# A change to a kernel

A Trainium2 kernel in raw Bass. Each change is traced through the code before it is run; then its result is given, and at the end why.

## The kernel

This version passes the check below.

~~~python
import concourse.bass as bass
from concourse import mybir
from contextlib import ExitStack
P = 128
def rectangles(n):
    room = -(-n * (n - 1) // 2 // P) * P
    for rows in range(n, 0, -1):
        found, j1, at = [], n, 0
        while j1 > 1:
            for r in range(min(rows, j1 - 1), 0, -1):
                rest = (j1 - r) * (j1 - r - 1) // 2
                left, step = j1 - r - 1, max(r - 1, 1)
                least = (left // step) * step * (step - 1) // 2
                if at + r * (j1 - 1) + rest + least <= room:
                    break
            found.append((j1 - r, j1, at))
            at += r * (j1 - 1)
            j1 -= r
        if at <= room:
            return found, room
    raise ValueError(n)
def chunk_rows(n_rows):
    return max(r for r in range(1, P + 1) if n_rows % r == 0)
def dlrm_tower(nc, cold_ids, hot_ids, dense, cold, hot, w_dense, w_pairs, b1, w2, b2, w3, out):
    fp32, fp32r, int32 = mybir.dt.float32, mybir.dt.float32r, mybir.dt.int32
    ACT, ALU = mybir.ActivationFunctionType, mybir.AluOpType
    B, D = dense.shape
    HOT = len(hot)
    N = 1 + len(cold) + HOT
    NC = 1 + len(cold)
    H1, H2 = w2.shape[1] * P, w2.shape[2]
    M1, M2 = H1 // P, H2 // P
    TILES = B // P
    SIDES = 2
    STEPS = TILES // SIDES
    SB = SIDES * P
    RECTANGLES, PLACES = rectangles(N)
    C = PLACES // P
    Q = 4
    GROUPS = [range(q, min(q + Q, NC)) for q in range(0, NC, Q)]
    S = 32
    R = chunk_rows(hot[0].shape[0])
    CH = [t.shape[0] // R for t in hot]
    assert all(t.shape[0] % R == 0 for t in hot)
    OH = 3
    PER_VISIT = 512 // SB
    LOTS = [range(h, min(h + PER_VISIT, HOT)) for h in range(0, HOT, PER_VISIT)]
    NT = 3
    VISITS = [("T", side, q) for side in range(SIDES) for q in range(len(GROUPS))] \
        + [("hot", 0, m) for m in range(len(LOTS))]
    per_step = [len(range(k, len(VISITS), NT)) for k in range(NT)]
    before_loop = [0] * NT
    for n in range(len(VISITS) - len(LOTS), len(VISITS)):
        before_loop[n % NT] += 1
    def visit(i, what, side, q):
        n = VISITS.index((what, side, q))
        return n % NT, i * per_step[n % NT] + (before_loop[n % NT] + n // NT)
    def filled(i, side, q):
        n = VISITS.index(("T", side, q))
        return n % NT, i * len(range(n % NT, SIDES * len(GROUPS), NT)) + (n // NT + 1)
    def on_scalar(q):
        return q % 2 == 0
    ctx = ExitStack()
    with ctx:
        def sb(name, shape, dt=fp32):
            return ctx.enter_context(nc.sbuf_tensor(name, shape, dt))
        def pb(name):
            return ctx.enter_context(nc.psum_tensor(name, [P, 512], fp32))
        def sem(name):
            return ctx.enter_context(nc.semaphore(name))
        idx = [sb(f"idx{s}", [P, NC - 1], int32) for s in range(SIDES)]
        rows = [sb(f"rows{s}", [P, NC, D]) for s in range(SIDES)]
        featT = [sb(f"featT{s}", [P, P * N + S]) for s in range(SIDES)]
        square = sb("square", [P, N - 1, S])
        pairs = sb("pairs", [P, PLACES])
        pairsT = [sb(f"pairsT_{x}", [P, C, SB], fp32r) for x in ("high", "low")]
        denseT = [sb(f"denseT_{x}", [P, SB], fp32r) for x in ("high", "low")]
        hid1 = sb("hid1", [P, M1, SB])
        hid2 = sb("hid2", [P, M2, SB])
        y_row = sb("y_row", [1, B])
        ident = sb("ident", [P, P])
        row_no_int = sb("row_no_int", [P, max(CH)], int32)
        row_no = sb("row_no", [P, max(CH)])
        ids_wide = sb("ids_wide", [P, HOT, SB], int32)
        onehot = [sb(f"onehot{o}", [P, max(CH), SB], fp32r) for o in range(OH)]
        table = [[sb(f"table{h}_{x}", [P, CH[h], D], fp32r) for x in ("high", "low")] for h in range(HOT)]
        wd = [sb(f"wd_{x}", [P, H1], fp32r) for x in ("high", "low")]
        wp = [sb(f"wp_{x}", [P, C, H1], fp32r) for x in ("high", "low")]
        STAGE = max(2 * H1, max(CH) * D)
        stage = [sb(f"stage{s}", [P, STAGE]) for s in range(2)]
        wd_sum = sb("wd_sum", [P, H1])
        w2s = sb("w2s", [P, M1, H2])
        w3s = sb("w3s", [P, M2])
        b1s = sb("b1s", [P, M1])
        b2s = sb("b2s", [P, M2])
        bankT = [pb(f"bankT{k}") for k in range(NT)]
        gram = ctx.enter_context(nc.psum_tensor("gram", [P, S, S], fp32))
        bankZ = pb("bankZ")
        bankH = [pb(f"bankH{k}") for k in range(2)]
        idx_loaded = [sem(f"idx_loaded{s}") for s in range(SIDES)]
        gathers_begun = sem("gathers_begun")
        dense_loaded = [sem(f"dense_loaded{s}") for s in range(SIDES)]
        rows_loaded = [[sem(f"rows_loaded{s}_{q}") for q in range(len(GROUPS))] for s in range(SIDES)]
        rows_used = [sem(f"rows_used{s}") for s in range(SIDES)]
        bankT_full = [sem(f"bankT_full{k}") for k in range(NT)]
        bankT_free = [sem(f"bankT_free{k}") for k in range(NT)]
        ident_zero = sem("ident_zero")
        ident_ready = sem("ident_ready")
        row_no_counted = sem("row_no_counted")
        row_no_ready = sem("row_no_ready")
        slack_ready = sem("slack_ready")
        small_loaded = sem("small_loaded")
        staged = [sem(f"staged{s}") for s in range(2)]
        wd_summed = sem("wd_summed")
        high_ready = sem("high_ready")
        split_ready = sem("split_ready")
        ids_wide_loaded = sem("ids_wide_loaded")
        onehot_ready = sem("onehot_ready")
        onehot_used = sem("onehot_used")
        gram_full = sem("gram_full")
        square_ready = sem("square_ready")
        pairs_ready = sem("pairs_ready")
        bankZ_full = sem("bankZ_full")
        pairsT_high_ready = sem("pairsT_high_ready")
        pairsT_ready = sem("pairsT_ready")
        denseT_ready = sem("denseT_ready")
        bankH_full = [sem(f"bankH_full{k}") for k in range(2)]
        hid1_ready = sem("hid1_ready")
        hid2_ready = sem("hid2_ready")
        y_taken = sem("y_taken")
        y_stored = sem("y_stored")
        ids_t = cold_ids.rearrange("(t p) f -> t p f", p=P)
        dense_t = dense.rearrange("(t p) d -> t p d", p=P)
        def staged_view(n, parts, width):
            return stage[n % 2][0:parts, 0:width]
        SPLITS = []
        for h in range(HOT):
            SPLITS.append((hot[h].rearrange("(c p) d -> p c d", p=R),
                           staged_view(len(SPLITS), R, CH[h] * D).rearrange("p (c d) -> p c d", d=D),
                           [table[h][x][0:R, :, :] for x in range(2)]))
        TABLES_SPLIT = len(SPLITS)
        for c in range(0, C, 2):
            m = min(2, C - c)
            SPLITS.append((w_pairs[:, c:c + m, :],
                           staged_view(len(SPLITS), P, m * H1).rearrange("p (c h) -> p c h", h=H1),
                           [wp[x][:, c:c + m, :] for x in range(2)]))
        DENSE_STAGE = len(SPLITS)
        dense_parts = stage[DENSE_STAGE % 2][:, 0:2 * H1].rearrange("p (a h) -> p a h", a=2)
        block = ctx.enter_context(nc.Block())
        def by_sample(side):
            return featT[side][:, 0:P * N].rearrange("p (b n) -> p b n", n=N)
        def wait(eng, semaphore, value):
            if not isinstance(value, int) or value > 0:
                eng.wait_ge(semaphore, value)
        @block.sync
        def _(sp):
            def load_tile(i, side):
                t = i * SIDES + side
                sp.dma_start(idx[side][:, :], ids_t[bass.ds(t, 1), :, :].rearrange("a p f -> p (a f)"))\
                  .then_inc(idx_loaded[side], 16)
                sp.dma_start(rows[side][:, 0, :], dense_t[bass.ds(t, 1), :, :].rearrange("a p d -> p (a d)"))\
                  .then_inc(dense_loaded[side], 16)
            def load_ids_wide(i):
                sp.dma_start(ids_wide[:, :, :], hot_ids[:, bass.ds(i * SB, SB)].partition_broadcast(P))\
                  .then_inc(ids_wide_loaded, 16)
            load_tile(0, 0)
            load_tile(0, 1)
            load_ids_wide(0)
            with sp.Fori(0, STEPS - 1) as i:
                sp.wait_ge(onehot_ready, (i + 1) * HOT)
                load_ids_wide(i + 1)
                for side in range(SIDES):
                    sp.wait_ge(rows_used[side], i + 1)
                    load_tile(i + 1, side)
            sp.wait_ge(y_taken, STEPS + 1)
            sp.dma_start(out.rearrange("b a -> a b"), y_row[:, :]).then_inc(y_stored, 16)
            sp.wait_ge(y_stored, 16)
        @block.gpsimd
        def _(pool):
            nc.gpsimd.memset(ident[:, :], 0.0).then_inc(ident_zero, 1)
            nc.gpsimd.iota(row_no_int[:, :], [[R, max(CH)]], base=0, channel_multiplier=1).then_inc(row_no_counted, 1)
            pool.wait_ge(ident_zero, 1)
            nc.gpsimd.affine_select(out=ident[:, :], in_=ident[:, :], compare_op=ALU.not_equal, fill=1.0,
                                    base=0, pattern=[[-1, P]], channel_multiplier=1).then_inc(ident_ready, 1)
            with pool.Fori(0, STEPS) as i:
                for side in range(SIDES):
                    pool.wait_ge(idx_loaded[side], i * 16 + 16)
                    nc.gpsimd.sem_inc(gathers_begun, 1)
                    for q, group in enumerate(GROUPS):
                        for slot in group:
                            if slot:
                                f = slot - 1
                                nc.gpsimd.indirect_dma_start(
                                    rows[side][:, slot, :], None, cold[f][:, :],
                                    bass.IndirectOffsetOnAxis(ap=idx[side][:, f:f + 1], axis=0),
                                ).then_inc(rows_loaded[side][q], 16)
        @block.tensor
        def _(pe):
            def hot_rows(i, m):
                k, before = visit(i, "hot", 0, m)
                wait(pe, bankT_free[k], before)
                for h in LOTS[m]:
                    pe.wait_ge(onehot_ready, (i + 1) * HOT + (h + 1))
                    o = bankT[k][:, (h - LOTS[m][0]) * SB:(h - LOTS[m][0] + 1) * SB]
                    hot1 = onehot[h % OH]
                    for c in range(CH[h]):
                        for x in range(2):
                            last = nc.tensor.matmul(o, table[h][x][0:R, c, :], hot1[0:R, c, :],
                                                    start=c == x == 0, stop=c == CH[h] - 1 and x == 1)
                    last.then_inc(onehot_used, 1)
            def transpose_group(i, side, q):
                k, before = visit(i, "T", side, q)
                gathered = len([slot for slot in GROUPS[q] if slot])
                pe.wait_ge(rows_loaded[side][q], i * (16 * gathered) + 16 * gathered)
                if q == 0:
                    pe.wait_ge(dense_loaded[side], i * 16 + 16)
                wait(pe, bankT_free[k], before)
                for n, slot in enumerate(GROUPS[q]):
                    last = nc.tensor.transpose(bankT[k][:, n * P:(n + 1) * P], rows[side][:, slot, :], ident[:, :])
                last.then_inc(bankT_full[k], 1)
            def products(i, side):
                upto = VISITS.index(("T", side, len(GROUPS) - 1))
                for k in range(NT):
                    pe.wait_ge(bankT_free[k], i * per_step[k] + (before_loop[k] + len(range(k, upto + 1, NT))))
                x = featT[side]
                for g in range(S):
                    for a in range(P // S):
                        at = (a * S + g) * N
                        last = nc.tensor.matmul(gram[a * S:(a + 1) * S, g, 0:N - 1], x[:, at:at + S],
                                                x[:, at + 1:at + N], start=True, stop=True)
                        if g == a == 0:
                            last.then_inc(rows_used[side], 1)
                last.then_inc(gram_full, 1)
            def transpose_pairs(i, side):
                pe.wait_ge(pairs_ready, i * SIDES + (side + 1))
                if side:
                    pe.wait_ge(pairsT_ready, i * SIDES + side)
                for c in range(C):
                    last = nc.tensor.transpose(bankZ[:, c * P:(c + 1) * P], pairs[:, c * P:(c + 1) * P], ident[:, :])
                last.then_inc(bankZ_full, 1)
            def layer1(i, half):
                for m in (2 * half, 2 * half + 1):
                    o = bankH[half][:, (m % 2) * SB:(m % 2 + 1) * SB]
                    w = slice(m * P, (m + 1) * P)
                    blocks = [([wd[x][:, w] for x in range(2)], [denseT[x][:, :] for x in range(2)])]
                    blocks += [([wp[x][:, c, w] for x in range(2)], [pairsT[x][:, c, :] for x in range(2)])
                               for c in range(C)]
                    for n, (weight, value) in enumerate(blocks):
                        nc.tensor.matmul(o, weight[0], value[0], start=n == 0, stop=False)
                        nc.tensor.matmul(o, weight[0], value[1], start=False, stop=False)
                        last = nc.tensor.matmul(o, weight[1], value[0], start=False, stop=n == C)
                last.then_inc(bankH_full[half], 1)
            def layer2(i):
                pe.wait_ge(hid1_ready, i * 2 + 2)
                for m in range(M2):
                    for c in range(M1):
                        last = nc.tensor.matmul(bankH[0][:, m * SB:(m + 1) * SB], w2s[:, c, m * P:(m + 1) * P],
                                                hid1[:, c, :], start=c == 0, stop=c == M1 - 1)
                last.then_inc(bankH_full[0], 1)
            def layer3(i):
                pe.wait_ge(hid2_ready, i + 1)
                for c in range(M2):
                    last = nc.tensor.matmul(bankH[1][0:1, 0:SB], w3s[:, c:c + 1], hid2[:, c, :],
                                            start=c == 0, stop=c == M2 - 1)
                last.then_inc(bankH_full[1], 1)
            def step(i, with_hot):
                def fill(m):
                    if with_hot and m < len(LOTS):
                        hot_rows(i, m)
                for q in range(len(GROUPS)):
                    transpose_group(i, 0, q)
                products(i, 0)
                transpose_group(i, 1, 0)
                transpose_group(i, 1, 1)
                transpose_pairs(i, 0)
                for q in range(2, len(GROUPS)):
                    transpose_group(i, 1, q)
                products(i, 1)
                fill(0)
                transpose_pairs(i, 1)
                fill(1)
                pe.wait_ge(denseT_ready, i * SIDES + SIDES)
                pe.wait_ge(pairsT_ready, i * SIDES + SIDES)
                layer1(i, 0)
                pe.wait_ge(y_taken, i + 1)
                layer1(i, 1)
                fill(2)
                layer2(i)
                for m in range(3, len(LOTS)):
                    fill(m)
                layer3(i)
            for side in range(SIDES):
                pe.wait_ge(slack_ready, side + 1)
            pe.wait_ge(split_ready, TABLES_SPLIT)
            for m in range(len(LOTS)):
                hot_rows(-1, m)
            pe.wait_ge(ident_ready, 1)
            pe.wait_ge(split_ready, len(SPLITS) + 1)
            pe.wait_ge(small_loaded, 4 * 16)
            with pe.Fori(0, STEPS - 1) as i:
                step(i, True)
            step(STEPS - 1, False)
        def copy_group(i, eng, copy, side, q):
            k, count = filled(i, side, q)
            eng.wait_ge(bankT_full[k], count)
            group = GROUPS[q]
            src = bankT[k][:, 0:len(group) * P].rearrange("p (n b) -> p n b", b=P)
            if q == 0:
                copy(denseT[0][:, side * P:(side + 1) * P], src[:, 0, :])
            dst = by_sample(side)[:, :, group[0]:group[-1] + 1].rearrange("p b n -> p n b")
            copy(dst, src).then_inc(bankT_free[k], 1)
        @block.scalar
        def _(act):
            nc.scalar.sem_inc(y_taken, 1)
            for dst, src in ((w2s[:, :, :], w2), (w3s[:, :], w3), (b1s[:, :], b1), (b2s[:, :], b2)):
                act.dma_start(dst, src).then_inc(small_loaded, 16)
            for n in range(DENSE_STAGE + 1):
                wait(act, split_ready, n - 1)
                view, src = (SPLITS[n][1], SPLITS[n][0]) if n < DENSE_STAGE else (dense_parts, w_dense)
                act.dma_start(view, src).then_inc(staged[n % 2], 16)
            def copy_hot(i, m):
                k, _ = visit(i, "hot", 0, m)
                act.wait_ge(onehot_used, (i + 1) * HOT + (LOTS[m][-1] + 1))
                lot, first = LOTS[m], NC + LOTS[m][0]
                src = bankT[k][:, 0:len(lot) * SB].rearrange("p (n s b) -> p n s b", s=SIDES, b=P)
                for side in range(SIDES):
                    last = nc.scalar.copy(by_sample(side)[:, :, first:first + len(lot)].rearrange("p b n -> p n b"),
                                          src[:, :, side, :])
                last.then_inc(bankT_free[k], 1)
            def pairs_high(i, side):
                act.wait_ge(bankZ_full, i * SIDES + (side + 1))
                nc.scalar.copy(pairsT[0][:, :, side * P:(side + 1) * P],
                               bankZ[:, 0:C * P].rearrange("p (c b) -> p c b", b=P)).then_inc(pairsT_high_ready, 1)
            def hidden1(i, half):
                act.wait_ge(bankH_full[half], i * 2 + 1)
                for m in (2 * half, 2 * half + 1):
                    last = nc.scalar.activation(hid1[:, m, :], bankH[half][:, (m % 2) * SB:(m % 2 + 1) * SB],
                                                ACT.Relu, bias=b1s[:, m:m + 1])
                last.then_inc(hid1_ready, 1)
            def step(i, with_hot):
                def fill(m):
                    if with_hot and m < len(LOTS):
                        copy_hot(i, m)
                for side in range(SIDES):
                    for q in range(len(GROUPS)):
                        if on_scalar(q):
                            copy_group(i, act, nc.scalar.copy, side, q)
                        if side == 1 and q == 1:
                            pairs_high(i, 0)
                fill(0)
                pairs_high(i, 1)
                fill(1)
                hidden1(i, 0)
                hidden1(i, 1)
                fill(2)
                act.wait_ge(bankH_full[0], i * 2 + 2)
                for m in range(M2):
                    last = nc.scalar.activation(hid2[:, m, :], bankH[0][:, m * SB:(m + 1) * SB],
                                                ACT.Relu, bias=b2s[:, m:m + 1])
                last.then_inc(hid2_ready, 1)
                for m in range(3, len(LOTS)):
                    fill(m)
                act.wait_ge(bankH_full[1], i * 2 + 2)
                nc.scalar.copy(y_row[:, bass.ds(i * SB, SB)], bankH[1][0:1, 0:SB]).then_inc(y_taken, 1)
            for m in range(len(LOTS)):
                copy_hot(-1, m)
            act.wait_ge(small_loaded, 4 * 16)
            with act.Fori(0, STEPS - 1) as i:
                step(i, True)
            step(STEPS - 1, False)
        @block.vector
        def _(dve):
            def split(n, source, parts):
                nc.vector.tensor_copy(parts[0], source).then_inc(high_ready, 1)
                dve.wait_ge(high_ready, n + 1)
                return nc.vector.tensor_tensor(parts[1], source, parts[0].bitcast(fp32), ALU.subtract)
            def onehots(i, h):
                if h == 0:
                    dve.wait_ge(ids_wide_loaded, i * 16 + 32)
                wait(dve, onehot_used, (i + 1) * HOT + (h - OH + 1))
                for c in range(CH[h]):
                    last = nc.vector.tensor_scalar(onehot[h % OH][0:R, c, :], ids_wide[0:R, h, :],
                                                   row_no[0:R, c:c + 1], None, ALU.is_equal)
                last.then_inc(onehot_ready, 1)
            def dense_low(i, side):
                k, before = visit(i, "T", side, 0)
                dve.wait_ge(bankT_free[k], before + 1)
                mine = slice(side * P, (side + 1) * P)
                nc.vector.tensor_tensor(denseT[1][:, mine], by_sample(side)[:, :, 0],
                                        denseT[0][:, mine].bitcast(fp32), ALU.subtract).then_inc(denseT_ready, 1)
            def triangle(i, side):
                dve.wait_ge(gram_full, i * SIDES + (side + 1))
                nc.vector.transpose(square[:, :, :], gram[:, :, 0:N - 1].rearrange("p g j -> p j g"))\
                  .then_inc(square_ready, 1)
                dve.wait_ge(square_ready, i * SIDES + (side + 1))
                for j0, j1, at in RECTANGLES:
                    width = j1 - 1
                    last = nc.vector.tensor_copy(
                        pairs[:, at:at + (j1 - j0) * width].rearrange("p (j i) -> p j i", i=width),
                        square[:, j0 - 1:j1 - 1, 0:width])
                last.then_inc(pairs_ready, 1)
            def pairs_low(i, side):
                dve.wait_ge(pairsT_high_ready, i * SIDES + (side + 1))
                mine = slice(side * P, (side + 1) * P)
                nc.vector.tensor_tensor(pairsT[1][:, :, mine], bankZ[:, 0:C * P].rearrange("p (c b) -> p c b", b=P),
                                        pairsT[0][:, :, mine].bitcast(fp32), ALU.subtract).then_inc(pairsT_ready, 1)
            def step(i, with_hot):
                def make(h):
                    if with_hot and h < HOT:
                        onehots(i, h)
                for side in range(SIDES):
                    dense_low(i, side)
                    for q in range(len(GROUPS)):
                        if not on_scalar(q):
                            copy_group(i, dve, nc.vector.tensor_copy, side, q)
                        if side == 1 and q == 1:
                            pairs_low(i, 0)
                    if side == 1:
                        for h in range(OH):
                            make(h)
                    triangle(i, side)
                make(OH)
                pairs_low(i, 1)
                for h in range(OH + 1, HOT):
                    make(h)
            for side in range(SIDES):
                nc.vector.memset(featT[side][:, P * N:P * N + S], 0.0).then_inc(slack_ready, 1)
            dve.wait_ge(row_no_counted, 1)
            nc.vector.tensor_copy(row_no[:, :], row_no_int[:, :]).then_inc(row_no_ready, 1)
            for n, (_, view, parts) in enumerate(SPLITS):
                dve.wait_ge(staged[n % 2], (n // 2 + 1) * 16)
                split(n, view, parts).then_inc(split_ready, 1)
            dve.wait_ge(staged[DENSE_STAGE % 2], (DENSE_STAGE // 2 + 1) * 16)
            nc.vector.tensor_tensor(wd_sum[:, :], dense_parts[:, 0, :], dense_parts[:, 1, :], ALU.add)\
              .then_inc(wd_summed, 1)
            dve.wait_ge(wd_summed, 1)
            split(DENSE_STAGE, wd_sum[:, :], [wd[x][:, :] for x in range(2)]).then_inc(split_ready, 1)
            dve.wait_ge(row_no_ready, 1)
            for h in range(HOT):
                onehots(-1, h)
            with dve.Fori(0, STEPS - 1) as i:
                step(i, True)
            step(STEPS - 1, False)
N_TABLES = 26
N_HOT = 7
def kernel(**inputs):
    import numpy as _np
    import concourse.bacc as _bacc
    from concourse import mybir as _mybir
    from concourse.bass_utils import run_bass_kernel_spmd as _run
    dense, ids = _np.asarray(inputs["r_dense_features"]), _np.asarray(inputs["ids"])
    tables = [_np.asarray(inputs[f"tbl_{f}"]) for f in range(N_TABLES)]
    w1, w2, w3 = (_np.asarray(inputs[n]) for n in ("W_top1", "W_top2", "W_top3"))
    d, n, h1, h2 = dense.shape[1], N_TABLES + 1, w1.shape[1], w2.shape[1]
    by_size = sorted(range(N_TABLES), key=lambda f: len(tables[f]))
    hot, cold = sorted(by_size[:N_HOT]), sorted(by_size[N_HOT:])
    feature = [0] + [1 + f for f in cold + hot]
    found, places = rectangles(n)
    w_pairs = _np.zeros((places, h1), w1.dtype)
    row = {}
    for i in range(n):
        for j in range(i + 1, n):
            row[i, j] = d + len(row)
    for j0, j1, at in found:
        for j in range(j0, j1):
            for i in range(j):
                pair = tuple(sorted((feature[i], feature[j])))
                w_pairs[at + (j - j0) * (j1 - 1) + i] = w1[row[pair]]
    w_pairs = w_pairs.reshape(-1, P, h1).transpose(1, 0, 2)
    w_dense = _np.stack([w1[0:d], w1[d + len(row):]], axis=1)
    arrays = {
        "cold_ids": ids[:, cold], "hot_ids": ids[:, hot].T, "dense": dense,
        **{f"tbl_{f}": tables[f] for f in range(N_TABLES)},
        "w_dense": w_dense, "w_pairs": w_pairs,
        "b1": _np.asarray(inputs["b_top1"]).reshape(-1, P).T,
        "w2": w2.reshape(-1, P, h2).transpose(1, 0, 2),
        "b2": _np.asarray(inputs["b_top2"]).reshape(-1, P).T,
        "w3": w3.reshape(-1, P).T,
    }
    nc = _bacc.Bacc("TRN2", target_bir_lowering=False, num_devices=1)
    given = {k: _np.ascontiguousarray(a) for k, a in arrays.items()}
    ap = {k: nc.dram_tensor(f"in_{k}", a.shape, _mybir.dt.from_np(a.dtype), kind="ExternalInput").ap()
          for k, a in given.items()}
    out = nc.dram_tensor("out_y", (dense.shape[0], 1), _mybir.dt.float32, kind="ExternalOutput").ap()
    dlrm_tower(nc, ap["cold_ids"], ap["hot_ids"], ap["dense"], [ap[f"tbl_{f}"] for f in cold],
               [ap[f"tbl_{f}"] for f in hot], ap["w_dense"], ap["w_pairs"],
               ap["b1"], ap["w2"], ap["b2"], ap["w3"], out)
    r = _run(nc, [{f"in_{k}": a for k, a in given.items()}], core_ids=[0])
    return r.results[0]["out_y"]
~~~

## The check

Each version is built for the chip and then run in the instruction-level simulator with its race detector on. The run must end, and the outputs must be finite and agree with the reference within bounds. A version can fail by a data race, a semaphore race, a deadlock, NaN or inf, wrong values, a read of memory that it has not written, or a refusal by the build. The simulator fills memory that was never written with NaN and refuses most reads of bytes that still belong to an earlier tile.

## Change 1, to the kernel above

~~~diff
--- before.py
+++ after.py
@@ -42,6 +42,7 @@
     R = chunk_rows(hot[0].shape[0])
     CH = [t.shape[0] // R for t in hot]
     assert all(t.shape[0] % R == 0 for t in hot)
+    NSTAGE = 3
     OH = 3
     PER_VISIT = 512 // SB
     LOTS = [range(h, min(h + PER_VISIT, HOT)) for h in range(0, HOT, PER_VISIT)]
@@ -60,6 +61,7 @@
         return n % NT, i * len(range(n % NT, SIDES * len(GROUPS), NT)) + (n // NT + 1)
     def on_scalar(q):
         return q % 2 == 0
+    BOTH, FIRST, SECOND = slice(0, SB), slice(0, P), slice(P, SB)
     ctx = ExitStack()
     with ctx:
         def sb(name, shape, dt=fp32):
@@ -87,7 +89,7 @@
         wd = [sb(f"wd_{x}", [P, H1], fp32r) for x in ("high", "low")]
         wp = [sb(f"wp_{x}", [P, C, H1], fp32r) for x in ("high", "low")]
         STAGE = max(2 * H1, max(CH) * D)
-        stage = [sb(f"stage{s}", [P, STAGE]) for s in range(2)]
+        stage = [sb(f"stage{s}", [P, STAGE]) for s in range(NSTAGE)]
         wd_sum = sb("wd_sum", [P, H1])
         w2s = sb("w2s", [P, M1, H2])
         w3s = sb("w3s", [P, M2])
@@ -110,7 +112,7 @@
         row_no_ready = sem("row_no_ready")
         slack_ready = sem("slack_ready")
         small_loaded = sem("small_loaded")
-        staged = [sem(f"staged{s}") for s in range(2)]
+        staged = [sem(f"staged{s}") for s in range(NSTAGE)]
         wd_summed = sem("wd_summed")
         high_ready = sem("high_ready")
         split_ready = sem("split_ready")
@@ -123,6 +125,7 @@
         bankZ_full = sem("bankZ_full")
         pairsT_high_ready = sem("pairsT_high_ready")
         pairsT_ready = sem("pairsT_ready")
+        dense_high_ready = sem("dense_high_ready")
         denseT_ready = sem("denseT_ready")
         bankH_full = [sem(f"bankH_full{k}") for k in range(2)]
         hid1_ready = sem("hid1_ready")
@@ -132,7 +135,7 @@
         ids_t = cold_ids.rearrange("(t p) f -> t p f", p=P)
         dense_t = dense.rearrange("(t p) d -> t p d", p=P)
         def staged_view(n, parts, width):
-            return stage[n % 2][0:parts, 0:width]
+            return stage[n % NSTAGE][0:parts, 0:width]
         SPLITS = []
         for h in range(HOT):
             SPLITS.append((hot[h].rearrange("(c p) d -> p c d", p=R),
@@ -145,7 +148,7 @@
                            staged_view(len(SPLITS), P, m * H1).rearrange("p (c h) -> p c h", h=H1),
                            [wp[x][:, c:c + m, :] for x in range(2)]))
         DENSE_STAGE = len(SPLITS)
-        dense_parts = stage[DENSE_STAGE % 2][:, 0:2 * H1].rearrange("p (a h) -> p a h", a=2)
+        dense_parts = stage[DENSE_STAGE % NSTAGE][:, 0:2 * H1].rearrange("p (a h) -> p a h", a=2)
         block = ctx.enter_context(nc.Block())
         def by_sample(side):
             return featT[side][:, 0:P * N].rearrange("p (b n) -> p b n", n=N)
@@ -164,8 +167,13 @@
                 sp.dma_start(ids_wide[:, :, :], hot_ids[:, bass.ds(i * SB, SB)].partition_broadcast(P))\
                   .then_inc(ids_wide_loaded, 16)
             load_tile(0, 0)
-            load_tile(0, 1)
             load_ids_wide(0)
+            for n in range(DENSE_STAGE + 1):
+                wait(sp, split_ready, n - NSTAGE + 1)
+                view, src = (SPLITS[n][1], SPLITS[n][0]) if n < DENSE_STAGE else (dense_parts, w_dense)
+                sp.dma_start(view, src).then_inc(staged[n % NSTAGE], 16)
+                if n == NSTAGE - 1:
+                    load_tile(0, 1)
             with sp.Fori(0, STEPS - 1) as i:
                 sp.wait_ge(onehot_ready, (i + 1) * HOT)
                 load_ids_wide(i + 1)
@@ -238,75 +246,86 @@
                 for c in range(C):
                     last = nc.tensor.transpose(bankZ[:, c * P:(c + 1) * P], pairs[:, c * P:(c + 1) * P], ident[:, :])
                 last.then_inc(bankZ_full, 1)
-            def layer1(i, half):
+            def layer1(n, cols, half):
+                if half:
+                    pe.wait_ge(y_taken, n + 1)
                 for m in (2 * half, 2 * half + 1):
-                    o = bankH[half][:, (m % 2) * SB:(m % 2 + 1) * SB]
-                    w = slice(m * P, (m + 1) * P)
-                    blocks = [([wd[x][:, w] for x in range(2)], [denseT[x][:, :] for x in range(2)])]
-                    blocks += [([wp[x][:, c, w] for x in range(2)], [pairsT[x][:, c, :] for x in range(2)])
+                    w, wide = slice(m * P, (m + 1) * P), cols.stop - cols.start
+                    o = bankH[half][:, (m % 2) * wide:(m % 2 + 1) * wide]
+                    blocks = [([wd[x][:, w] for x in range(2)], [denseT[x][:, cols] for x in range(2)])]
+                    blocks += [([wp[x][:, c, w] for x in range(2)], [pairsT[x][:, c, cols] for x in range(2)])
                                for c in range(C)]
-                    for n, (weight, value) in enumerate(blocks):
-                        nc.tensor.matmul(o, weight[0], value[0], start=n == 0, stop=False)
+                    for b, (weight, value) in enumerate(blocks):
+                        nc.tensor.matmul(o, weight[0], value[0], start=b == 0, stop=False)
                         nc.tensor.matmul(o, weight[0], value[1], start=False, stop=False)
-                        last = nc.tensor.matmul(o, weight[1], value[0], start=False, stop=n == C)
+                        last = nc.tensor.matmul(o, weight[1], value[0], start=False, stop=b == C)
                 last.then_inc(bankH_full[half], 1)
-            def layer2(i):
-                pe.wait_ge(hid1_ready, i * 2 + 2)
+            def layer2(n, cols):
+                pe.wait_ge(hid1_ready, n * 2 + 2)
+                wide = cols.stop - cols.start
                 for m in range(M2):
                     for c in range(M1):
-                        last = nc.tensor.matmul(bankH[0][:, m * SB:(m + 1) * SB], w2s[:, c, m * P:(m + 1) * P],
-                                                hid1[:, c, :], start=c == 0, stop=c == M1 - 1)
+                        last = nc.tensor.matmul(bankH[0][:, m * wide:(m + 1) * wide], w2s[:, c, m * P:(m + 1) * P],
+                                                hid1[:, c, cols], start=c == 0, stop=c == M1 - 1)
                 last.then_inc(bankH_full[0], 1)
-            def layer3(i):
-                pe.wait_ge(hid2_ready, i + 1)
+            def layer3(n, cols):
+                pe.wait_ge(hid2_ready, n + 1)
                 for c in range(M2):
-                    last = nc.tensor.matmul(bankH[1][0:1, 0:SB], w3s[:, c:c + 1], hid2[:, c, :],
-                                            start=c == 0, stop=c == M2 - 1)
+                    last = nc.tensor.matmul(bankH[1][0:1, 0:cols.stop - cols.start], w3s[:, c:c + 1],
+                                            hid2[:, c, cols], start=c == 0, stop=c == M2 - 1)
                 last.then_inc(bankH_full[1], 1)
-            def step(i, with_hot):
-                def fill(m):
-                    if with_hot and m < len(LOTS):
-                        hot_rows(i, m)
+            def network(n, cols):
+                layer1(n, cols, 0)
+                layer1(n, cols, 1)
+                layer2(n, cols)
+                layer3(n, cols)
+            def step(i, first=False, last=False):
                 for q in range(len(GROUPS)):
                     transpose_group(i, 0, q)
                 products(i, 0)
+                if not first:
+                    pe.wait_ge(pairsT_ready, i * SIDES)
+                    pe.wait_ge(denseT_ready, i * SIDES)
+                    layer1(i - 1, BOTH, 0)
+                    layer1(i - 1, BOTH, 1)
+                transpose_pairs(i, 0)
+                if not first:
+                    layer2(i - 1, BOTH)
                 transpose_group(i, 1, 0)
                 transpose_group(i, 1, 1)
-                transpose_pairs(i, 0)
+                if not first:
+                    layer3(i - 1, BOTH)
                 for q in range(2, len(GROUPS)):
                     transpose_group(i, 1, q)
+                    if last and q == 2:
+                        pe.wait_ge(pairsT_ready, i * SIDES + 1)
+                        pe.wait_ge(denseT_ready, i * SIDES + 1)
+                        network(i, FIRST)
                 products(i, 1)
-                fill(0)
-                transpose_pairs(i, 1)
-                fill(1)
-                pe.wait_ge(denseT_ready, i * SIDES + SIDES)
-                pe.wait_ge(pairsT_ready, i * SIDES + SIDES)
-                layer1(i, 0)
-                pe.wait_ge(y_taken, i + 1)
-                layer1(i, 1)
-                fill(2)
-                layer2(i)
-                for m in range(3, len(LOTS)):
-                    fill(m)
-                layer3(i)
+                for m in range(len(LOTS)):
+                    if m == 2 or (last and m == 0):
+                        transpose_pairs(i, 1)
+                    if not last:
+                        hot_rows(i, m)
             for side in range(SIDES):
                 pe.wait_ge(slack_ready, side + 1)
-            pe.wait_ge(split_ready, TABLES_SPLIT)
             for m in range(len(LOTS)):
                 hot_rows(-1, m)
             pe.wait_ge(ident_ready, 1)
             pe.wait_ge(split_ready, len(SPLITS) + 1)
             pe.wait_ge(small_loaded, 4 * 16)
-            with pe.Fori(0, STEPS - 1) as i:
-                step(i, True)
-            step(STEPS - 1, False)
+            step(0, first=True)
+            with pe.Fori(1, STEPS - 1) as i:
+                step(i)
+            step(STEPS - 1, last=True)
+            pe.wait_ge(pairsT_ready, STEPS * SIDES)
+            pe.wait_ge(denseT_ready, STEPS * SIDES)
+            network(STEPS, SECOND)
         def copy_group(i, eng, copy, side, q):
             k, count = filled(i, side, q)
             eng.wait_ge(bankT_full[k], count)
             group = GROUPS[q]
             src = bankT[k][:, 0:len(group) * P].rearrange("p (n b) -> p n b", b=P)
-            if q == 0:
-                copy(denseT[0][:, side * P:(side + 1) * P], src[:, 0, :])
             dst = by_sample(side)[:, :, group[0]:group[-1] + 1].rearrange("p b n -> p n b")
             copy(dst, src).then_inc(bankT_free[k], 1)
         @block.scalar
@@ -314,10 +333,9 @@
             nc.scalar.sem_inc(y_taken, 1)
             for dst, src in ((w2s[:, :, :], w2), (w3s[:, :], w3), (b1s[:, :], b1), (b2s[:, :], b2)):
                 act.dma_start(dst, src).then_inc(small_loaded, 16)
-            for n in range(DENSE_STAGE + 1):
-                wait(act, split_ready, n - 1)
-                view, src = (SPLITS[n][1], SPLITS[n][0]) if n < DENSE_STAGE else (dense_parts, w_dense)
-                act.dma_start(view, src).then_inc(staged[n % 2], 16)
+            def high(n, source, part):
+                act.wait_ge(staged[n % NSTAGE], (n // NSTAGE + 1) * 16)
+                nc.scalar.copy(part, source).then_inc(high_ready, 1)
             def copy_hot(i, m):
                 k, _ = visit(i, "hot", 0, m)
                 act.wait_ge(onehot_used, (i + 1) * HOT + (LOTS[m][-1] + 1))
@@ -331,49 +349,68 @@
                 act.wait_ge(bankZ_full, i * SIDES + (side + 1))
                 nc.scalar.copy(pairsT[0][:, :, side * P:(side + 1) * P],
                                bankZ[:, 0:C * P].rearrange("p (c b) -> p c b", b=P)).then_inc(pairsT_high_ready, 1)
-            def hidden1(i, half):
-                act.wait_ge(bankH_full[half], i * 2 + 1)
-                for m in (2 * half, 2 * half + 1):
-                    last = nc.scalar.activation(hid1[:, m, :], bankH[half][:, (m % 2) * SB:(m % 2 + 1) * SB],
-                                                ACT.Relu, bias=b1s[:, m:m + 1])
-                last.then_inc(hid1_ready, 1)
-            def step(i, with_hot):
-                def fill(m):
-                    if with_hot and m < len(LOTS):
-                        copy_hot(i, m)
-                for side in range(SIDES):
-                    for q in range(len(GROUPS)):
-                        if on_scalar(q):
-                            copy_group(i, act, nc.scalar.copy, side, q)
-                        if side == 1 and q == 1:
-                            pairs_high(i, 0)
-                fill(0)
-                pairs_high(i, 1)
-                fill(1)
-                hidden1(i, 0)
-                hidden1(i, 1)
-                fill(2)
-                act.wait_ge(bankH_full[0], i * 2 + 2)
+            def hidden1(n, cols):
+                wide = cols.stop - cols.start
+                for half in range(2):
+                    act.wait_ge(bankH_full[half], n * 2 + 1)
+                    for m in (2 * half, 2 * half + 1):
+                        last = nc.scalar.activation(hid1[:, m, cols], bankH[half][:, (m % 2) * wide:(m % 2 + 1) * wide],
+                                                    ACT.Relu, bias=b1s[:, m:m + 1])
+                    last.then_inc(hid1_ready, 1)
+            def hidden2(n, cols):
+                wide = cols.stop - cols.start
+                act.wait_ge(bankH_full[0], n * 2 + 2)
                 for m in range(M2):
-                    last = nc.scalar.activation(hid2[:, m, :], bankH[0][:, m * SB:(m + 1) * SB],
+                    last = nc.scalar.activation(hid2[:, m, cols], bankH[0][:, m * wide:(m + 1) * wide],
                                                 ACT.Relu, bias=b2s[:, m:m + 1])
                 last.then_inc(hid2_ready, 1)
-                for m in range(3, len(LOTS)):
-                    fill(m)
-                act.wait_ge(bankH_full[1], i * 2 + 2)
-                nc.scalar.copy(y_row[:, bass.ds(i * SB, SB)], bankH[1][0:1, 0:SB]).then_inc(y_taken, 1)
+            def result(n, start, wide):
+                act.wait_ge(bankH_full[1], n * 2 + 2)
+                nc.scalar.copy(y_row[:, bass.ds(start, wide)], bankH[1][0:1, 0:wide]).then_inc(y_taken, 1)
+            def step(i, first=False, last=False):
+                for q in range(0, len(GROUPS), 2):
+                    copy_group(i, act, nc.scalar.copy, 0, q)
+                if not first:
+                    hidden1(i - 1, BOTH)
+                pairs_high(i, 0)
+                if not first:
+                    hidden2(i - 1, BOTH)
+                copy_group(i, act, nc.scalar.copy, 1, 0)
+                if not first:
+                    result(i - 1, (i - 1) * SB, SB)
+                for q in range(2, len(GROUPS), 2):
+                    copy_group(i, act, nc.scalar.copy, 1, q)
+                    if last and q == 2:
+                        hidden1(i, FIRST)
+                        hidden2(i, FIRST)
+                        result(i, i * SB, P)
+                for m in range(len(LOTS)):
+                    if m == 2 or (last and m == 0):
+                        pairs_high(i, 1)
+                    if not last:
+                        copy_hot(i, m)
+            for n, (_, view, parts) in enumerate(SPLITS[:TABLES_SPLIT]):
+                high(n, view, parts[0])
+            for n, (_, view, parts) in enumerate(SPLITS[TABLES_SPLIT:], TABLES_SPLIT):
+                high(n, view, parts[0])
+            act.wait_ge(wd_summed, 1)
+            nc.scalar.copy(wd[0][:, :], wd_sum[:, :]).then_inc(high_ready, 1)
             for m in range(len(LOTS)):
                 copy_hot(-1, m)
             act.wait_ge(small_loaded, 4 * 16)
-            with act.Fori(0, STEPS - 1) as i:
-                step(i, True)
-            step(STEPS - 1, False)
+            step(0, first=True)
+            with act.Fori(1, STEPS - 1) as i:
+                step(i)
+            step(STEPS - 1, last=True)
+            hidden1(STEPS, SECOND)
+            hidden2(STEPS, SECOND)
+            result(STEPS, STEPS * SB - P, P)
         @block.vector
         def _(dve):
-            def split(n, source, parts):
-                nc.vector.tensor_copy(parts[0], source).then_inc(high_ready, 1)
+            def low(n, source, parts):
                 dve.wait_ge(high_ready, n + 1)
-                return nc.vector.tensor_tensor(parts[1], source, parts[0].bitcast(fp32), ALU.subtract)
+                nc.vector.tensor_tensor(parts[1], source, parts[0].bitcast(fp32), ALU.subtract)\
+                  .then_inc(split_ready, 1)
             def onehots(i, h):
                 if h == 0:
                     dve.wait_ge(ids_wide_loaded, i * 16 + 32)
@@ -382,12 +419,14 @@
                     last = nc.vector.tensor_scalar(onehot[h % OH][0:R, c, :], ids_wide[0:R, h, :],
                                                    row_no[0:R, c:c + 1], None, ALU.is_equal)
                 last.then_inc(onehot_ready, 1)
-            def dense_low(i, side):
+            def dense_parts_of(i, side):
                 k, before = visit(i, "T", side, 0)
                 dve.wait_ge(bankT_free[k], before + 1)
-                mine = slice(side * P, (side + 1) * P)
-                nc.vector.tensor_tensor(denseT[1][:, mine], by_sample(side)[:, :, 0],
-                                        denseT[0][:, mine].bitcast(fp32), ALU.subtract).then_inc(denseT_ready, 1)
+                source, mine = by_sample(side)[:, :, 0], slice(side * P, (side + 1) * P)
+                nc.vector.tensor_copy(denseT[0][:, mine], source).then_inc(dense_high_ready, 1)
+                dve.wait_ge(dense_high_ready, i * SIDES + (side + 1))
+                nc.vector.tensor_tensor(denseT[1][:, mine], source, denseT[0][:, mine].bitcast(fp32),
+                                        ALU.subtract).then_inc(denseT_ready, 1)
             def triangle(i, side):
                 dve.wait_ge(gram_full, i * SIDES + (side + 1))
                 nc.vector.transpose(square[:, :, :], gram[:, :, 0:N - 1].rearrange("p g j -> p j g"))\
@@ -404,43 +443,44 @@
                 mine = slice(side * P, (side + 1) * P)
                 nc.vector.tensor_tensor(pairsT[1][:, :, mine], bankZ[:, 0:C * P].rearrange("p (c b) -> p c b", b=P),
                                         pairsT[0][:, :, mine].bitcast(fp32), ALU.subtract).then_inc(pairsT_ready, 1)
-            def step(i, with_hot):
-                def make(h):
-                    if with_hot and h < HOT:
-                        onehots(i, h)
-                for side in range(SIDES):
-                    dense_low(i, side)
-                    for q in range(len(GROUPS)):
-                        if not on_scalar(q):
-                            copy_group(i, dve, nc.vector.tensor_copy, side, q)
-                        if side == 1 and q == 1:
-                            pairs_low(i, 0)
-                    if side == 1:
-                        for h in range(OH):
-                            make(h)
-                    triangle(i, side)
-                make(OH)
+            def step(i, last=False):
+                def make(*which):
+                    if not last:
+                        for h in which:
+                            onehots(i, h)
+                for q in range(1, len(GROUPS), 2):
+                    copy_group(i, dve, nc.vector.tensor_copy, 0, q)
+                triangle(i, 0)
+                pairs_low(i, 0)
+                dense_parts_of(i, 0)
+                make(0)
+                copy_group(i, dve, nc.vector.tensor_copy, 1, 1)
+                make(1)
+                copy_group(i, dve, nc.vector.tensor_copy, 1, 3)
+                dense_parts_of(i, 1)
+                make(2)
+                triangle(i, 1)
+                make(*range(OH, HOT))
                 pairs_low(i, 1)
-                for h in range(OH + 1, HOT):
-                    make(h)
             for side in range(SIDES):
                 nc.vector.memset(featT[side][:, P * N:P * N + S], 0.0).then_inc(slack_ready, 1)
             dve.wait_ge(row_no_counted, 1)
             nc.vector.tensor_copy(row_no[:, :], row_no_int[:, :]).then_inc(row_no_ready, 1)
-            for n, (_, view, parts) in enumerate(SPLITS):
-                dve.wait_ge(staged[n % 2], (n // 2 + 1) * 16)
-                split(n, view, parts).then_inc(split_ready, 1)
-            dve.wait_ge(staged[DENSE_STAGE % 2], (DENSE_STAGE // 2 + 1) * 16)
+            dve.wait_ge(row_no_ready, 1)
+            for h in range(HOT):
+                _, view, parts = SPLITS[h]
+                low(h, view, parts)
+                dve.wait_ge(split_ready, h + 1)
+                onehots(-1, h)
+            for n, (_, view, parts) in enumerate(SPLITS[TABLES_SPLIT:], TABLES_SPLIT):
+                low(n, view, parts)
+            dve.wait_ge(staged[DENSE_STAGE % NSTAGE], (DENSE_STAGE // NSTAGE + 1) * 16)
             nc.vector.tensor_tensor(wd_sum[:, :], dense_parts[:, 0, :], dense_parts[:, 1, :], ALU.add)\
               .then_inc(wd_summed, 1)
-            dve.wait_ge(wd_summed, 1)
-            split(DENSE_STAGE, wd_sum[:, :], [wd[x][:, :] for x in range(2)]).then_inc(split_ready, 1)
-            dve.wait_ge(row_no_ready, 1)
-            for h in range(HOT):
-                onehots(-1, h)
+            low(DENSE_STAGE, wd_sum[:, :], [wd[x][:, :] for x in range(2)])
             with dve.Fori(0, STEPS - 1) as i:
-                step(i, True)
-            step(STEPS - 1, False)
+                step(i)
+            step(STEPS - 1, last=True)
 N_TABLES = 26
 N_HOT = 7
 def kernel(**inputs):
~~~

### Trace

1. Hunks in order.
- `NSTAGE = 3`; `BOTH, FIRST, SECOND` column slices.
- `stage` and `staged` grow from two to three; new semaphore `dense_high_ready`; `staged_view` and `dense_parts` use `% NSTAGE`.
- SP: weight staging moves here from ACT; `load_tile(0, 1)` is issued after `n == 2`.
- PE: `layer1/2/3` take `(n, cols)` and run one step late; the last step runs `network(i, FIRST)`, and a tail runs `network(STEPS, SECOND)`. The `TABLES_SPLIT` wait goes.
- `copy_group`: the `denseT[0]` copy goes.
- ACT: writes the high parts (`high`); `hidden1/2` and `result` follow the late network.
- DVE: `low`, `dense_parts_of`, a new step order; the first one-hots interleave with the table splits.

2. Constants: 26 tables and 7 hot give N=27, NC=20, five groups, and lots {0,1},{2,3},{4,5},{6}. 351 pairs round to 384, so C=3. There are 7+2=9 splits and DENSE_STAGE=9. With NT=3, `per_step`=[5,5,4] and `before_loop`=[1,2,1].

3. Does staging reuse a slot too early? SP waits `split_ready, n - NSTAGE + 1`. For n=3 that is 1, so `low(0)` is done, and `low` itself waited for `high_ready`, so both readers of slot 0 are done. For n=9 it is 7: split 6 is done. `staged[0]` serves n=0,3,6,9; ACT waits 16, 32, 48 and DVE waits 64 = (9//3+1)*16. Each increment follows the previous wait through the split chain. Closed.

4. Who writes the table parts before PE reads them? `high(h)` by ACT, then `low(h)`, then `dve.wait_ge(split_ready, h + 1)`, then `onehots(-1, h)`. PE's `pe.wait_ge(onehot_ready, (i + 1) * HOT + (h + 1))` therefore covers both parts, and the removed `TABLES_SPLIT` wait is not missed. For `wd`, `high_ready` reaches 10 after `wd_summed`; `low(9)` waits for 10. The fp32r outputs come from an ACT copy and a DVE subtract.

5. Can the preamble deadlock? `onehots(-1, 6)` needs `onehot_used` 4, which PE reaches in lots 0 and 1 with bank waits of 0. PE's lot 3 has n=13, k=1 and wait -5+2+4=1, so it needs `copy_hot(-1, 0)`. ACT reaches that after all the highs, which need only SP and DVE. DVE's remaining lows do not need PE's lot 3. No cycle.

6. Does late `layer1(i-1, BOTH)` meet new writes of `denseT` or `pairsT`? In step i, DVE reaches `dense_parts_of(i, 0)` after `pairs_low(i, 0)`, which waits `pairsT_high_ready` 2i+1. ACT's `pairs_high(i, 0)` follows `hidden1(i-1)` and waits for `bankZ_full`, which PE raises after both layer-1 halves. The Trainium skill states that matmuls start and complete in program order. So the old values are read first. PE's own waits of 2i on both semaphores show that the values from step i-1 exist.

7. bankZ, `pairs`, gram. `transpose_pairs(i, 0)` has no `side` wait, but `pe.wait_ge(pairsT_ready, i * SIDES)` precedes it for i≥1, so `pairs_low(i-1, 1)` has released bankZ. `triangle(i, 1)` rewrites `pairs` after `pairs_low(i, 0)`, hence after PE's transposes. gram is rewritten only after a `pairs_ready` wait. Closed.

8. Does the middle loop hang? PE order: lots 0, 1, `transpose_pairs(i, 1)`, lots 2, 3. DVE: `make(0)`, `make(1)`, `make(2)`, triangle, `make(3..6)`, `pairs_low(i, 1)`. `make(6)` needs four uses, all from lots 0 and 1. ACT takes lots 0, 1, then `pairs_high`. The transposes need `pairs_ready` 2i+2, made before `make(3)`. No cycle.

9. Does featT lose its dense column before DVE reads it? Both `dense_parts_of` reads precede `make(3)` on DVE, and PE passes all hot lots before the next step's q=0 transposes, which ACT copies. For side 1 in step i the wait is on bank 2 at 4i+4, after that group's copy. The high copy and the subtraction have `dense_high_ready` between them, counting 2i+side+1.

10. bankH. `layer1(n, cols, 1)` waits `y_taken, n + 1`. `layer2` waits `hid1_ready` 2n+2, after both banks were read. `layer3` waits `hid2_ready` n+1, so `hidden2` has left bankH[0] before another `layer1` writes it. In the last step FIRST has n=STEPS-1 and needs `y_taken` STEPS: one initial plus STEPS-1 results. SECOND has n=STEPS and needs STEPS+1. Consistent. A 128-wide pair occupies 256 of 512 columns. hid1 FIRST is rewritten after `layer2(i-1)`, through `hidden2(i-1)`.

11. How many `y_taken` increments are there now? Initial `nc.scalar.sem_inc(y_taken, 1)`: 1. `result(i - 1, ...)` in steps 1..STEPS-1: STEPS-1, total STEPS. `result(i, i * SB, P)` in the last step: total STEPS+1. `result(STEPS, STEPS * SB - P, P)`: total STEPS+2. Before the change the total was 1+STEPS.

12. Does the consumer follow? SP's tail falls between two hunks and is unaltered: `sp.wait_ge(y_taken, STEPS + 1)`, then `sp.dma_start(out.rearrange("b a -> a b"), y_row[:, :])`. It is met by the FIRST result. The DMA reads all B elements of `y_row`, while ACT's last copy writes `[STEPS*SB - P, STEPS*SB)`, the last 128, afterwards.

13. Might something else hold SP until the last result? SP's loop ends with `rows_used` STEPS-1 and the last `load_tile`, all earlier. Nothing returns from SP to ACT either: no engine but SP waits on `y_stored`. Between the FIRST result and the last one stand PE's remaining group transposes, `products(i, 1)`, `transpose_pairs(i, 1)` and three layers, so the store has ample time to start. The read of `y_row` and ACT's write of its tail have no ordering.

14. Space: one more STAGE buffer; the table sizes are not given, so the total cannot be formed.

15. The handovers checked close, apart from the output store. The forecast is a data race on `y_row` between SP's output DMA and the last `result` copy, met on any schedule the counts allow. The same bytes are unwritten at that moment, so a NaN output or an unwritten read is the other face of the fault; the detector naming the unordered pair is the likelier first report.

Verdict before the run: it fails with a data race (chance of passing: 3 in 100).

### Result

The version read memory that it had not written, or went out of bounds.

~~~text
RuntimeError: Attempt to read data for sbuf tensor y_row (id: 20) accessed memory that's partially uninitialized
~~~

## Trying a fix

Steps 11 to 13 found this fault. The message names `y_row`, partially uninitialized: `sp.wait_ge(y_taken, STEPS + 1)` is met by the FIRST result, while the total is now STEPS+2, so the last 128 elements are unwritten when the store reads them. The wait has to count STEPS+2.

~~~diff
--- before.py
+++ after.py
@@ -181,5 +181,5 @@
                     sp.wait_ge(rows_used[side], i + 1)
                     load_tile(i + 1, side)
-            sp.wait_ge(y_taken, STEPS + 1)
+            sp.wait_ge(y_taken, STEPS + 2)
             sp.dma_start(out.rearrange("b a -> a b"), y_row[:, :]).then_inc(y_stored, 16)
             sp.wait_ge(y_stored, 16)
~~~

The increments of `y_taken` are one initial, STEPS-1 in the steps, one FIRST and one SECOND, so STEPS+2 is reached exactly once and only after the last copy. SP holds nothing that ACT needs by then, so no new deadlock arises. The remaining risk is a second fault hidden by the early stop, such as a race among the reordered handovers of `hid1`, `featT` or the banks; the trace and a recount find none. Chance of passing: 88 in 100.

The patched version failed with a data race.

~~~text
PsumBankConflict: PSUM bank conflict (core 0): Activation READ(bankZ) and the earlier PE WRITE(bankZ) both use PSUM bank 5, partitions 0-31, and nothing orders them: the earlier instruction is PE instruction #3779 and engine Activation is only synchronized with PE instructions through #3776. Two engines may not access one 2048-byte PSUM bank within the same 32-partition quadrant at the same time, reads included and whether or not their bytes overlap (here partitions 0-127 on PE and 0-127 on Activation): the bank is one single-ported RAM per partition and the hardware does not arbitrate. On trn2 the NEFF runs to completion and NRT reports TRAINIUM_NC_ERROR_TYPE_PSUM_COLLISION (NRT_EXEC_COMPLETED_WITH_ERR, code 1004), a colliding read can return corrupted data and a colliding Activation or DVE write is mostly dropped; measured for every pairing of a PE write, an Activation read or write and a DVE read or write in one block, clean across quadrants and across banks. Order the two with a semaphore wait, or put them on different banks. (neuron-cc's scheduler fences such pairs, in a pass co
~~~

### A second try, on top of the first

The unwritten read of `y_row` no longer shows; a second fault that it hid now does. The message, cut at its end, names bank 5: Activation reads `bankZ`, unordered after PE write #3779, with synchronization only through #3776. In the last step `if m == 2 or (last and m == 0):` holds at m=0 and again at m=2, on both PE and ACT, so side 1 is transposed and copied twice. With C=3, #3776 is likely the last transpose of the first round and #3779 of the second. PE's repeat waits for `pairs_ready` and `pairsT_ready` counts already met, and ACT's two `bankZ_full` waits ask for one value, already met by the first round. A repair can run each once when `last`, with both conditions excluding m=2 there.

~~~diff
--- before.py
+++ after.py
@@ -304,5 +304,5 @@
                 products(i, 1)
                 for m in range(len(LOTS)):
-                    if m == 2 or (last and m == 0):
+                    if m == (0 if last else 2):
                         transpose_pairs(i, 1)
                     if not last:
@@ -386,5 +386,5 @@
                         result(i, i * SB, P)
                 for m in range(len(LOTS)):
-                    if m == 2 or (last and m == 0):
+                    if m == (0 if last else 2):
                         pairs_high(i, 1)
                     if not last:
~~~

Each step now raises `bankZ_full` and `pairsT_high_ready` twice, the last one included, matching the waits of `pairs_high` and `pairs_low`. The `bankZ` writes of side 1 wait for the low half of side 0, and nothing writes the bank afterwards. Steps before the last keep their order. The tail's `pairsT_ready` wait still covers both halves. A further hidden fault in the split network remains possible, but recounting its `bankH`, `hid1` and `y_taken` waits shows none. Chance of passing: 91 in 100.

The patched version passed the check.

The last run confirms both repairs together: the full store wait, and one side-1 transpose and copy in the last step. The patch cures both faults and gives up no overlap that the change sought. The two condition hunks were run only as a pair, so neither is proven alone, and the patched version was not run on a chip. The first try's claim that "the trace and a recount find none" was false: the next run showed the doubled transposes.

## Why change 1 failed

Where a wait for at least a count is all that orders the writes of a buffer before a read of the whole of it, the count must be one that cannot be reached before the last of those writes is done. Before the change each step made one `y_taken` increment after its copy, so STEPS + 1 covered all of `y_row`.

A chip would likely be harmed (not run). The PE tail and ACT work lie between the two results, and no later store corrects `out`, so stale bytes would stand in the last 128 outputs.

The second rule is that two engines may not access one PSUM bank within the same quadrant at the same time, reads included and whether or not their bytes overlap. A producer that rewrites a bank must therefore be ordered after the bank's last readers on other engines. Before the change each side was transposed once per step, and the next round's `pairsT_ready` wait counted the previous round's readers. The repeated round of side 1 waits for the same `pairsT_ready` count as the first round of side 1, which is already met, so nothing orders it after the first round's readers.

The trace in hindsight. Steps 11 to 13 reached the cause of the first failure with correct counts. Step 15 then ranked "a data race on `y_row`" above the unwritten read, assuming that the detector would name the pair first. Step 13 had already said that the store "has ample time to start" before the last copy. The read therefore comes first, and those bytes had no earlier writer, which the check lists as a failure of its own.

Step 8 tried only the middle loop's lot order and never put `last=True` into the lot condition. So step 7's "Closed." does not hold for bankZ in the last step, as the second run shows, and step 15's "apart from the output store" leaves this handover out.

Step 9 also miscounts. For side 1, n=5 is on bank 2 and `before` is 4i+2, so the wait is 4i+3, not 4i+4. Its conclusion stands.

To carry over. When a change splits a loop's last result into parts, recount every wait on that result's semaphore, and evaluate each `last` condition over its whole loop. If the early reader meets bytes with no earlier writer, expect the unwritten read to be reported.
